# A change to a kernel

A Trainium2 kernel in raw Bass. Each change is traced through the code before it is run; then its result is given, and at the end why.

## The inputs

From the reference program:

~~~python
kernel_name = 'mk_gnn_resnorm_d4_gnn_r64_6934a2'
~~~

The reference program's inputs, by name, type and shape:

~~~text
x: float32 [100000, 64]
src: int32 [50000]
dst: int32 [50000]
edge_weight: float32 [50000]
edge_weight1: float32 [50000, 1]
L0_gnn_W0: float32 [6, 64, 128]
L0_gnn_b0: float32 [128]
L0_gnn_W1: float32 [6, 128, 64]
L0_gnn_b1: float32 [64]
L1_gnn_W_sl: float32 [64, 64]
L1_gnn_b_sl: float32 [64]
L1_gnn_W_sr: float32 [64, 64]
L1_gnn_Wg_l: float32 [64, 256]
L1_gnn_bg_l: float32 [256]
L1_gnn_Wg_r: float32 [64, 256]
L1_gnn_bg_r: float32 [256]
L1_gnn_att: float32 [4, 64]
L1_gnn_b_gat: float32 [64]
L1_gnn_gamma: float32 [64]
L1_gnn_beta: float32 [64]
L2_gnn_W: float32 [64, 64]
L2_gnn_root: float32 [64, 64]
L2_gnn_bias: float32 [64]
L3_gnn_W: float32 [64, 256]
L3_gnn_att_src: float32 [4, 64]
L3_gnn_att_dst: float32 [4, 64]
L3_gnn_bias: float32 [256]
L3_gnn_dense_w: float32 [256, 64]
L3_gnn_dense_b: float32 [64]
~~~

## The kernel

This version passes the check below. Parts that the changes do not touch are left out, as marked.

~~~python
import concourse.bass as bass
from concourse import mybir
from concourse.alu_op_type import AluOpType as ALU
from contextlib import ExitStack
F32 = mybir.dt.float32
I32 = mybir.dt.int32
ACT = mybir.ActivationFunctionType
AX = mybir.AxisListType
N = 100000
E = 50000
D = 64
HID = 128
HOPS = 5
HEADS = 4
P = 128
TB = 4
LANES = 4
ROUNDS = -(-E // (P * TB * LANES))
TILES = ROUNDS * LANES * TB
EP = TILES * P
# ... lines 21 to 27 stand in the diff
LOW = -1.0e30
ENGINES = ("sync", "gpsimd", "scalar", "vector", "tensor")
class Steps:
# ... lines 31 to 38 stand in the diff
            if key not in self.sems:
                self.sems[key] = [self.nc.alloc_semaphore(f"done_{key[1]}_{lane}"), 0]
# ... lines 41 to 47 stand in the diff
            return
        waited = False
        r = i + shift
        for a in after:
            l, n, back = a if isinstance(a, tuple) else (lane, a, 0)
            k, upto = self.place[(l, n)]
            value = (r - back) * self.per[k] + (self.base[k] + upto)
            if isinstance(value, int) and value <= 0:
                continue
            eng.wait_ge(self.sems[k][0], value)
            if which in ("gpsimd", "sync"):
                eng.sem_inc(self.sems["waits_" + which][0], 1)
            waited = True
        made = fn(eng, r)
        if dmas:
            assert len(made) == dmas, (name, len(made), dmas)
            for m in made:
                m.then_inc(self.sems[key][0], 16)
# ... lines 66 to 72 stand in the diff
                if not dmas:
                    eng.sem_inc(self.sems[key][0], n)
                else:
                    scratch, source = self.sems["scratch"]
                    at = self.sems["scratch_used"]
                    self.sems["scratch_used"] += 1
# ... lines 79 to 85 stand in the diff
        body, last = [], []
        for l in range(self.lanes):
            m = (l + self.ahead) % self.lanes
            nxt = 1 if l + self.ahead >= self.lanes else 0
# ... lines 90 to 97 stand in the diff
                self.credits[k] = self.per[k]
                self.base[k] += self.per[k]
        block = self.nc.Block()
# ... lines 101 to 117 stand in the diff
                                eng.wait_ge(self.sems[k][0], self.base[k] + self.per[k] * self.rounds)
                program_of(block, which)(program)
        for k in self.base:
            self.sems[k][1] = self.base[k] + self.per[k] * self.rounds
def program_of(block, which):
    return {"sync": block.sync, "gpsimd": block.gpsimd, "scalar": block.scalar,
            "vector": block.vector, "tensor": block.tensor}[which]
def ds(i, n):
    return bass.ds(i, n)
class Line:
    def __init__(self, steps, lane, first=()):
        self.steps, self.lane, self.n, self.after = steps, lane, 0, list(first)
        self.dma = 0
        self.stores = 0
    def _add(self, engine, fn, dmas=0, kind=""):
        self.n += 1
        name = f"{kind}{self.dma}" if dmas else f"s{self.n}"
        self.dma += bool(dmas)
        self.steps.step(self.lane, name, engine, fn, self.after, dmas)
        return name
    def on(self, engine, fn):
        self.after = [self._add(engine, fn)]
    def load(self, fn, dmas):
        self.after = [self._add("sync", fn, dmas, "load")]
    def store(self, fn, dmas=1):
        return self._add("sync", fn, dmas, "store")
def bass_gnn_resnorm(nc, x, src, dst, edge_weight, edge_weight1, W0, b0, W1, b1, W_sl, b_sl, W_sr, Wg_l, bg_l,
                     Wg_r, bg_r, att, b_gat, gamma, beta, L2W, L2root, L2bias, L3W, att_src, att_dst,
                     L3bias, dense_w, dense_b, out):
    stack = ExitStack()
    sems = {"waits_" + e: [nc.alloc_semaphore("waits_" + e), 0] for e in ("gpsimd", "sync")}
    def dram(name, shape, dt=F32):
        return nc.dram_tensor(name, shape, dt, kind="Internal").ap()
    named = {}
    def sb(ctx, name, shape, dt=F32):
        named[name] = named.get(name, 0) + 1
        return ctx.enter_context(nc.sbuf_tensor(f"{name}_{named[name]}", shape, dt))
# ... lines 155 to 157 left out
    place = dram("place_of_node", (CB, 2), I32)
    x0 = dram("x0", (CB, D))
    xc = dram("xc", (EP, D))
    hop = [xc] + [dram(f"hop{k}", (EP, D)) for k in range(1, HOPS + 1)]
    ytab = [dram(f"y{k}", (EP, D)) for k in range(HOPS + 1)]
    utab = [dram(f"u{k}", (EP, D)) for k in range(HOPS)] + [ytab[HOPS]]
    x1, hh, x2, x3 = (dram(n, (CB + EP, D)) for n in ("x1", "h_sage", "x2", "x3"))
    x4 = dram("x4", (CB + EP, D))
    agg = dram("agg", (EP, D))
    hs_t = dram("source_features", (EP, D))
    agg4 = dram("agg_heads", (EP, HEADS * D))
    PS = [stack.enter_context(nc.psum_tensor(f"bank{b}", [P, 512], F32)) for b in range(8)]
    ident = sb(stack, "ident", [P, P])
    ones = sb(stack, "ones_row", [1, P])
    eps_col = sb(stack, "eps_col", [P, 1])
    last_row = sb(stack, "last_row", [P, 1])
    dstc = sb(stack, "dst_of_edge", [P, TILES + 1])
    comb = sb(stack, "row_of_source", [P, TILES], I32)
    posx = sb(stack, "compact_row_of_source", [P, TILES], I32)
    lastx = sb(stack, "row_of_last_edge", [P, TILES], I32)
    scat = sb(stack, "node_to_write", [P, TILES], I32)
    dsti = sb(stack, "dst_index", [P, TILES], I32)
    srci = sb(stack, "src_index", [P, TILES], I32)
# ... lines 181 to 187 stand in the diff
        dst_s.append(sb(stack, f"dst_slot{l}", [P, TB + 1]))
        w_s.append(sb(stack, f"weight_slot{l}", [P, TB]))
        rows.append(sb(stack, f"dst_rows{l}", [P, TB, P], I32))
        M.append(sb(stack, f"same_dst{l}", [P, TB, P]))
        C.append(sb(stack, f"goes_on{l}", [P, TB, P]))
        G.append(sb(stack, f"gathered{l}", [P, TB, 2, D]))
        S.append(sb(stack, f"sums{l}", [P, TB, HEADS * D + HEADS]))
        Z.append(sb(stack, f"work{l}", [P, TB * D]))
    sems["scratch"] = (sb(stack, "credit_scratch", [16, 8 * 64]), x[0:16, 0:8])
    sems["scratch_used"] = 0
    def phase(lanes=1, rounds=1, ahead=0):
        return Steps(nc, sems, lanes, rounds, ahead)
    wts = {}
    with nc.allow_non_contiguous_dma(reason="small weights"):
        with ExitStack() as ctx:
            raw = {}
# ... lines 204 to 210 left out
            w_sb("w00", [P, 2, P])
            w_sb("w10", [P, 2, P])
# ... lines 213 to 232 left out
            big = sb(ctx, "big", [P, CB // P, 2], I32)
            padv = sb(ctx, "padv", [1, 512], I32)
            zero = sb(ctx, "zero", [P, 256])
            def clear(eng, r):
                for t in (*wts.values(), t_gl, t_b3):
                    eng.memset(t[:], 0.0)
                for l in range(LANES):
# ... lines 240 to 246 stand in the diff
                eng.memset(big[:, :, 0], ABSENT)
                eng.memset(big[:, :, 1], 0)
                eng.memset(zero[:], 0.0)
                eng.memset(ones[:], 1.0)
                eng.memset(eps_col[:], EPS)
                return eng.memset(dstc[:, 0:1], -1.0)
            def clear2(eng, r):
                eng.memset(wts["center"][0:D, 0:D], -1.0 / D)
                eng.memset(wts["center"][D:P, D:P], -1.0 / D)
                eng.memset(wts["mean"][0:D, 0:D], 1.0 / D)
                return eng.memset(wts["mean"][D:P, D:P], 1.0 / D)
            ln.on("vector", clear)
            ln.on("vector", clear2)
            def loads(eng, r):
                d = []
                def put(o, i_):
                    d.append(eng.dma_start(o, i_))
# ... lines 264 to 296 left out
                put(t_ad[:, :], att_dst.rearrange("h d -> d h"))
                put(t_b3[:, :], L3bias.rearrange("(h p) -> p h", h=HEADS))
                row = lambda a: a.rearrange("(a n) -> a n", a=1)
                put(row(dst_p[1:E + 1]), row(dst))
                put(row(src_p[0:E]), row(src))
                put(row(w_p[0:E]), row(edge_weight))
                put(row(dst_p[0:1]), padv[0:1, 510:511])
                put(row(dst_p[EP + 1:EP + 2]), padv[0:1, 510:511])
                at = E
                while at < EP:
                    n = min(EP - at, 500)
# ... lines 308 to 322 stand in the diff
                def dma_start(self, o, i_):
                    count[0] += 1
                    return 0
            loads(Fake(), 0)
            ln.load(loads, count[0])
            def iotas(eng, r):
                return eng.affine_select(out=ident[:], in_=ident[:], compare_op=ALU.not_equal, fill=1.0, base=0,
# ... lines 330 to 383 left out
                    e.tensor_scalar(wts["bd_gmean"][sl, sl], t_m[sl, :], q, None, ALU.mult)
# ... lines 385 to 394 left out
    def seg_scan(ln, ctx, tag, vals, outs, go, kind, reverse=False):
# ... lines 396 to 400 left out
        o0, o1, none = (ALU.mult, ALU.add, 0.0) if kind == "sum" else (ALU.add, ALU.max, LOW)
# ... lines 402 to 450 left out
    last = sb(stack, "is_last", [AB, SC])
# ... lines 452 to 454 left out
    with ExitStack() as ctx:
        st = phase()
        ln = Line(st, 0)
# ... lines 458 to 475 left out
        ln.on("gpsimd", lambda e, r: e.iota(ri[:].rearrange("a (g p) -> a g p", g=TB), pattern=[[1, TB], [TB, P]],
                                            base=0, channel_multiplier=SC))
# ... lines 478 to 508 left out
    def fetch(l, cols, weight=None):
# ... lines 510 to 518 left out
    def fetch_all(l, cols, weight=None):
# ... lines 520 to 554 left out
    def block_rows(tab, l, r, w=D, base=0):
        return tab[ds((r * LANES + l) * (TB * P) + base, TB * P), :].rearrange("(p k) d -> p k d", k=TB)
    def sums(st, l, rhs, width, first):
        for k in range(TB):
            def main(e, r, k=k):
                return e.matmul(PS[k][:, 0:width], M[l][:, k, :], rhs(k), start=True, stop=False)
            def carry(e, r, k=k):
                pl = l if k else (l - 1) % LANES
                pk = (k - 1) % TB
                return e.matmul(PS[k][:, 0:width], C[l][96:P, k, :], S[pl][96:P, pk, 0:width], start=False, stop=True)
            prev_lane, back = (l - 1) % LANES, (1 if l == 0 else 0)
            st.step(l, f"main{k}", "tensor", main, (first if k == 0 else []) + [(prev_lane, f"out{k}", back)])
            before = f"out{k - 1}" if k else (prev_lane, f"out{TB - 1}", back)
            st.step(l, f"carry{k}", "tensor", carry, [before])
# ... lines 569 to 575 stand in the diff
                    fetch_all(l, [index], scale), [(l, "store", 1)], early=True)
            st.step(l, "rows", "sync", load_rows(l), [(l, "store", 1)], dmas=1, early=True)
            if add is not None:
                st.step(l, "extra", "sync", lambda e, r, l=l: [e.dma_start(
                    Z[l][:].rearrange("p (k d) -> p k d", k=TB), block_rows(add, l, r))],
                    [(l, "store", 1)], dmas=1, early=True)
            st.step(l, "gather", "gpsimd", gather(l, [(tab, lambda l, k: G[l][:, k, 0, :], 0, top)]), ["fetch"],
                    dmas=TB, early=True)
            st.step(l, "mask", "vector", masks(l, weight is not None), ["fetch", "rows"], early=True)
            sums(st, l, lambda k, l=l: G[l][:, k, 0, :], D, ["mask", "gather"])
            if add is not None:
                st.step(l, "post", "vector", lambda e, r, l=l: e.tensor_tensor(
                    Z[l][:].rearrange("p (k d) -> p k d", k=TB), Z[l][:].rearrange("p (k d) -> p k d", k=TB),
                    S[l][:, :, 0:D], ALU.add), [f"out{TB - 1}", "extra"])
            elif scale is not None:
                st.step(l, "post", "vector", lambda e, r, l=l: e.tensor_tensor(
                    Z[l][:].rearrange("p (k d) -> p k d", k=TB), S[l][:, :, 0:D],
                    w_s[l][:].rearrange("p (k a) -> p k a", a=1).to_broadcast([P, TB, D]), ALU.mult),
                    [f"out{TB - 1}"])
            direct = add is None and scale is None
            st.step(l, "store", "sync", lambda e, r, l=l: [e.dma_start(
# ... lines 597 to 604 stand in the diff
                t0 = r * (LANES * TB) + l * TB
                e.tensor_copy(G[l][:, :, 0, 0:2].bitcast(I32), own[:, ds(t0, TB), :])
                return e.tensor_copy(idx_s[l][:, 0, :], scat[:, ds(t0, TB)])
            st.step(l, "fetch", "vector", fe, [(l, "store_p", 1)], early=True)
            def sc(e, r, l=l):
                return [e.indirect_dma_start(
                    out=place, out_offset=bass.IndirectOffsetOnAxis(ap=idx_s[l][:, 0, k:k + 1], axis=0),
# ... lines 612 to 619 stand in the diff
            st.step(l, "gather2", "gpsimd", gather(l, [
                (place, lambda l, k: G[l][:, k, 1, 0:2].bitcast(I32), 0, N - 1),
                (x, lambda l, k: G[l][:, k, 0, :], 1, N - 1)]), ["fetch"], dmas=2 * TB, early=True)
            def keep(e, r, l=l):
                return e.tensor_copy(found[:, ds(r * (LANES * TB) + l * TB, TB), :], G[l][:, :, 1, 0:2].bitcast(I32))
# ... lines 625 to 631 stand in the diff
            ln = Line(st, 0)
            pf, sf, v = (sb(ctx, n, [P, TILES]) for n in ("pf", "sf", "v"))
            def a(e, r):
                e.tensor_copy(pf[:], found[:, :, 0])
                e.tensor_copy(sf[:], srci[:])
                e.tensor_copy(posx[:], found[:, :, 0])
                return e.tensor_tensor(norm[:], wd[:], found[:, :, 1].bitcast(F32), ALU.mult)
            ln.on("vector", a)
            ln.on("vector", lambda e, r: e.tensor_scalar(v[:], pf[:], float(ABSENT), None, ALU.is_lt))
            ln.on("vector", lambda e, r: e.scalar_tensor_tensor(pf[:], pf[:], float(CB), sf[:], ALU.add, ALU.subtract))
            ln.on("vector", lambda e, r: e.tensor_tensor(pf[:], pf[:], v[:], ALU.mult))
            ln.on("vector", lambda e, r: e.tensor_tensor(comb[:], pf[:], sf[:], ALU.add))
            st.run()
# ... lines 645 to 650 stand in the diff
                (tab, lambda l, k: G[l][:, k, 0, :], 0, CB + EP - 1),
                (tab, lambda l, k: G[l][:, k, 1, :], 1, CB + EP - 1)]), ["fetch"], dmas=2 * TB, early=True)
            st.step(l, "store", "sync", lambda e, r, l=l: [e.dma_start(block_rows(hs_t, l, r), G[l][:, :, 0, :])],
                    ["gather2"], dmas=1)
            pv, bk = (l - 1) % LANES, (1 if l == 0 else 0)
            for k in range(TB):
                def tr(e, r, k=k, l=l):
                    return e.transpose(PS[k][:, 0:P], G[l][:, k, :, :].rearrange("p a d -> p (a d)"), ident[:])
                st.step(l, f"tr{k}", "tensor", tr, (["gather2"] if k == 0 else []) + [(pv, f"cp{k}", bk)])
                st.step(l, f"cp{k}", "scalar", lambda e, r, k=k, l=l: e.copy(M[l][:, k, :], PS[k][:, 0:P]),
# ... lines 661 to 669 left out
                if v2:
# ... lines 671 to 676 left out
                    def rd(e, r, k=k, l=l, zb=zb):
                        t = r * (LANES * TB) + (l * TB + k)
                        return e.tensor_reduce(LG[:, ds(t, 1), :].rearrange("p a h -> p (a h)"),
                                               zb[1][:].rearrange("p (h d) -> p h d", d=D), AX.X, ALU.add)
                    st.step(l, f"rd{k}", "vector", rd, [f"at{k}"])
                else:
                    st.step(l, f"zc{k}", "scalar", lambda e, r, k=k, l=l, zb=zb: e.copy(
                        zb[0][:, 0:2 * HEADS], PS[4 + k][:, 0:2 * HEADS]),
                        [f"z{k}", (l, f"rd{k - 2}", 0) if k >= 2 else (pv, f"rd{k + 2}", bk)])
                    def rd(e, r, k=k, l=l, zb=zb):
                        t = r * (LANES * TB) + (l * TB + k)
                        z = zb[0][:, 0:2 * HEADS]
                        return e.scalar_tensor_tensor(LG[:, ds(t, 1), :].rearrange("p a h -> p (a h)"), z, 0.2, z,
# ... lines 690 to 695 stand in the diff
            ln = Line(st, 0)
            pen = sb(ctx, "pen", [AB, SC])
            a = [sb(ctx, f"smx_a{h}", [AB, SC]) for h in range(HEADS)]
            b = [sb(ctx, f"smx_b{h}", [AB, SC]) for h in range(HEADS)]
            mx = sb(ctx, "smx_m", [P, TILES, HEADS])
            ln.on("vector", lambda e, r: e.tensor_scalar(pen[:], cont[:], -1.0, -LOW, ALU.add, ALU.mult))
            for h in range(HEADS):
                to_scan(ln, h, LG[:, :, h], a[h][:])
            seg_scan(ln, ctx, "m", [x_[:] for x_ in a], [x_[:] for x_ in b], pen[:], "max")
            def only_last(e, r):
                for h in range(HEADS):
                    m = e.tensor_tensor(b[h][:], b[h][:], last[:], ALU.mult)
# ... lines 708 to 712 left out
            ln.on("vector", lambda e, r: e.tensor_tensor(mx[:], mx[:], LG[:, :, HEADS:], ALU.max))
            def sub(e, r):
                e.tensor_tensor(AE[:, :, 0:HEADS], LG[:, :, 0:HEADS], mx[:], ALU.subtract)
                return e.tensor_tensor(AE[:, :, HEADS:], LG[:, :, HEADS:], mx[:], ALU.subtract)
# ... lines 717 to 723 stand in the diff
            O = [sb(ctx, f"heads{l}", [P, TB, HEADS * D]) for l in range(LANES)]
            st = phase(LANES, ROUNDS, ahead=2)
            W = HEADS * D
            for l in range(LANES):
                def fe(e, r, l=l):
                    t0 = r * (LANES * TB) + l * TB
                    e.tensor_copy(ae[l][:], AE[:, ds(t0, TB), :])
                    return e.tensor_copy(dst_s[l][:, :], dstc[:, ds(t0, TB + 1)])
                st.step(l, "fetch", "vector", fe, [(l, "store", 1)], early=True)
                st.step(l, "rows", "sync", load_rows(l), [(l, "store", 1)], dmas=1, early=True)
# ... lines 734 to 754 left out
                def own_term(e, r, l=l):
                    for k in range(TB):
                        m = e.tensor_tensor(
                            O[l][:, k, :].rearrange("p (h d) -> p h d", h=HEADS),
                            G[l][:, k, 1:2, :].to_broadcast([P, HEADS, D]),
                            ae[l][:, k, HEADS:].rearrange("p (h a) -> p h a", a=1).to_broadcast([P, HEADS, D]), ALU.mult)
                    return m
                st.step(l, "own", "vector", own_term, [f"out{TB - 1}"])
                st.step(l, "whole", "vector", lambda e, r, l=l: e.tensor_tensor(O[l][:], O[l][:], S[l][:, :, 0:W], ALU.add),
                        ["own"])
                def share(e, r, l=l, den=den):
                    for k in range(TB):
                        o = O[l][:, k, :].rearrange("p (h d) -> p h d", h=HEADS)
                        m = e.tensor_tensor(o, o, den[:, k, :].rearrange("p (h a) -> p h a", a=1)
                                            .to_broadcast([P, HEADS, D]), ALU.mult)
                    return m
# ... lines 771 to 806 stand in the diff
            def f(e, r):
                for q in range(4):
                    m = e.transpose(bank[0][:, q * P:(q + 1) * P], rowsb[:, q * step + at:q * step + at + P], ident[:])
                return m
            ln.on("tensor", f)
            ln.on("scalar", lambda e, r: e.copy(into, bank[0][:, :]))
        def unturn(into, cols, tab, base):
            def f(e, r):
                for q in range(4):
                    m = e.transpose(bank[0][:, q * P:(q + 1) * P], cols[:, q * P:(q + 1) * P], ident[:])
# ... lines 817 to 820 left out
        def mm(b, pairs):
# ... lines 822 to 826 left out
        def bias(into, b, v):
            ln.on("scalar", lambda e, r: e.activation(into, bank[b][:, :], ACT.Identity, bias=wts[v][:, 0:1]))
        def stt(o, a, s, b, o0, o1):
            ln.on("vector", lambda e, r: e.scalar_tensor_tensor(o, a, s, b, o0, o1))
        def tt(o, a, b, op):
# ... lines 832 to 843 left out
        def sage(o, xT, aT=None):
            mm(1, [(wts["bd_sr"][:], xT)] + ([(wts["bd_sl"][:], aT)] if aT is not None else []))
            bias(o, 1, "v_bsl")
        def gat1(o, xT, pairs):
# ... lines 848 to 856 left out
        def layer2(o, xT, aT=None):
# ... lines 858 to 862 left out
        def layer3(o, xT, pairs):
# ... lines 864 to 866 left out
            tt(a, a, xT, ALU.add)
            norm_to(o, a)
        def heads(stackw):
            g = buf("g", NB * HEADS * D)
            pairs = []
            W = HEADS * D
            for q in range(2):
                for c in range(2):
                    t = buf(f"gt{q}{c}")
                    turn(t, g, step=2 * W, at=q * W + c * P)
                    pairs.append((wts[stackw][:, c, q, :], t))
# ... lines 878 to 917 stand in the diff
            y = buf("y", NB * K6 * D)
            yv = y.rearrange("p (k m d) -> p k m d", k=NB, m=K6)
            ln.load(lambda e, r: [e.dma_start(catv[:, :, m, :], tab[ds((r * 2 + l) * (P * NB), P * NB), :]
                                              .rearrange("(p k) d -> p k d", k=NB)) for m, tab in enumerate(hop)], K6)
            for half in range(2):
                ts = []
                for c in range(3):
                    t = buf(f"t{c}")
                    o["turn"](t, cat[:, half * 4 * K6 * D:], step=K6 * D, at=c * P)
                    ts.append((wts["w0cat"][:, c, :], t))
                o["mm"](1, ts)
                h = buf("a")
                o["bias"](h, 1, "v_b0")
                o["stt"](h, h, 0.01, h, ALU.mult, ALU.max)
                for pair in range(2):
                    def ymm(e, r, pair=pair):
                        for j in range(2):
                            c = pair * 2 + j
                            m = e.matmul(bank[2 + j][:, 0:K6 * D], h[:, c * P:(c + 1) * P],
                                         wts["w1cat"][:].rearrange("p k d -> p (k d)"), start=True, stop=True)
                        return m
                    ln.on("tensor", ymm)
                    def ycp(e, r, pair=pair, half=half):
                        for j in range(2):
                            k = half * 4 + pair * 2 + j
                            m = e.copy(y[:, k * K6 * D:(k + 1) * K6 * D], bank[2 + j][:, 0:K6 * D])
                        return m
                    ln.on("scalar", ycp)
# ... lines 946 to 955 stand in the diff
            if kind == "x1":
                o["load"]([(r1, xc, 0), (r2, utab[0], 0)])
                o["turn"](xT, r1)
                o["turn"](aT, r2)
                ln.on("vector", lambda e, r: e.tensor_scalar(aT, aT, wts["v_b1"][:, 0:1], None, ALU.add))
                o["stt"](aT, aT, 0.01, aT, ALU.mult, ALU.max)
                o["tt"](aT, aT, xT, ALU.add)
                o["norm"](b, aT)
                o["unturn"](buf("o"), b, x1, CB)
            elif kind == "h":
                o["load"]([(r1, x1, CB), (r2, agg, 0)])
                o["turn"](xT, r1)
                o["turn"](aT, r2)
                o["sage"](b, xT, aT)
                o["unturn"](buf("o"), b, hh, CB)
            elif kind == "x3":
                o["load"]([(r1, x2, CB), (r2, agg, 0)])
                o["turn"](xT, r1)
                o["turn"](aT, r2)
                o["layer2"](b, xT, aT)
                o["unturn"](buf("o"), b, x3, CB)
            else:
                g = buf("g", NB * HEADS * D)
                tab, to, w = (x1, x2, "gl_stack") if kind == "x2" else (x3, x4, "g3_stack")
                o["load"]([(r1, tab, CB), (g, agg4, 0)])
                o["turn"](xT, r1)
# ... lines 982 to 988 stand in the diff
        ln.load(lambda e, r: [e.dma_start(out.rearrange("(a n) d -> a (n d)", a=32),
                                          x4[0:N, :].rearrange("(a n) d -> a (n d)", a=32))], 1)
        ln.on("vector", lambda e, r: e.memset(Z[0][:], 0.0))
        st.run()
        st = phase(LANES, ROUNDS, ahead=2)
        for l in range(LANES):
            st.step(l, "fetch", "vector", fetch_all(l, [scat]), [(l, "store_p", 1)], early=True)
            st.step(l, "feats", "sync", lambda e, r, l=l: [e.dma_start(G[l][:, :, 0, :], block_rows(x4, l, r, base=CB))],
                    [(l, "store_p", 1)], dmas=1, early=True)
            def sc(e, r, l=l):
                return [e.indirect_dma_start(
                    out=out, out_offset=bass.IndirectOffsetOnAxis(ap=idx_s[l][:, 0, k:k + 1], axis=0),
# ... lines 1001 to 1028 stand in the diff
        "L1_gnn_W_sl", "L1_gnn_b_sl", "L1_gnn_W_sr", "L1_gnn_Wg_l", "L1_gnn_bg_l", "L1_gnn_Wg_r", "L1_gnn_bg_r",
        "L1_gnn_att", "L1_gnn_b_gat", "L1_gnn_gamma", "L1_gnn_beta", "L2_gnn_W", "L2_gnn_root", "L2_gnn_bias",
        "L3_gnn_W", "L3_gnn_att_src", "L3_gnn_att_dst", "L3_gnn_bias", "L3_gnn_dense_w", "L3_gnn_dense_b"]
def kernel(**inputs):
    import numpy as _np
# ... lines 1034 to 1038 left out
    for name in _INS:
        a = _np.ascontiguousarray(inputs[name])
        arrays[f"in_{name}_dram"] = a
        args.append(nc.dram_tensor(f"in_{name}_dram", a.shape, _mybir.dt.from_np(a.dtype), kind="ExternalInput").ap())
    args.append(nc.dram_tensor("out_0_dram", (N, D), _mybir.dt.float32, kind="ExternalOutput").ap())
# ... lines 1044 to 1046 left out
~~~

## The check

Each version is built for the chip and then run in the instruction-level simulator with its race detector on. The run must end, and the outputs must be finite and agree with the reference within bounds. A version can fail by a data race, a semaphore race, a deadlock, NaN or inf, wrong values, a read of memory that it has not written, or a refusal by the build. The simulator fills memory that was never written with NaN and refuses most reads of bytes that still belong to an earlier tile. The race detector takes semaphore waits and drains, with what follows from them, as order. Queue order serves between TensorE's matmuls and transposes, except in the row-tile case below; on another engine it does not order a compute instruction's write after an earlier compute instruction's read, whatever the distance. It also counts as data races, when nothing orders them, two engines on one PSUM bank and 32-partition quadrant, reads included; two matmuls from different row tiles of one tiling mode into one bank and quadrant; and two Pool instructions in which different Q7 cores both read or both write the same 16 partitions, the cores being counted from each operand's start partition. A wait on an engine's compute instruction covers its earlier compute instructions. Most reads of SBUF or PSUM bytes last written under another tensor's name are refused, padding included.

## Change 1, to the kernel above

~~~diff
--- before.py
+++ after.py
@@ -21,7 +21,9 @@
 AB = EP // (P * TB)
 SC = P * TB
 NB = 8
-CB = -(-N // (P * NB)) * P * NB
+NODE_ROUNDS = 4
+CB = NODE_ROUNDS * ROUNDS * P * NB
+assert CB >= N
 ABSENT = 1 << 20
 NO_NODE = (1 << 17) - 1
 EPS = 1e-5
@@ -31,8 +33,8 @@
     totals = {}
     def __init__(self, nc, sems, lanes, rounds, ahead=0):
         self.nc, self.sems, self.lanes, self.rounds, self.ahead = nc, sems, lanes, rounds, ahead
-        self.list, self.place, self.per, self.base = [], {}, {}, {}
-    def step(self, lane, name, engine, fn, after, dmas=0, early=False):
+        self.list, self.late, self.place, self.per, self.base = [], [], {}, {}, {}
+    def step(self, lane, name, engine, fn, after, dmas=0, early=False, late=False):
         key = (lane, name if dmas else engine)
         amount = 16 * dmas if dmas else 1
         if key not in self.base:
@@ -41,7 +43,8 @@
             self.base[key], self.per[key] = self.sems[key][1], 0
         self.per[key] += amount
         self.place[(lane, name)] = (key, self.per[key])
-        self.list.append((lane, name, engine, fn, after, dmas, early, key))
+        entry = (lane, name, engine, fn, after, dmas, early, key)
+        (self.late if late else self.list).append(entry)
     def emit(self, eng, which, i, s, shift):
         lane, name, engine, fn, after, dmas, early, key = s
         if engine != which:
@@ -66,7 +69,7 @@
         else:
             made.then_inc(self.sems[key][0], 1)
     def credit(self, eng, which):
-        for lane, name, engine, fn, after, dmas, early, key in self.list:
+        for lane, name, engine, fn, after, dmas, early, key in self.list + self.late:
             if engine == which and key in self.credits:
                 n = self.credits[key]
                 del self.credits[key]
@@ -79,7 +82,8 @@
                     eng.dma_start(scratch[:, 8 * at:8 * at + 8], source).then_inc(self.sems[key][0], n)
     def sequence(self):
         if not self.ahead:
-            return [], [(s, 0) for s in self.list], [(s, 0) for s in self.list]
+            whole = [(s, 0) for s in self.list]
+            return [], whole, whole
         early = [[s for s in self.list if s[0] == l and s[6]] for l in range(self.lanes)]
         main = [[s for s in self.list if s[0] == l and not s[6]] for l in range(self.lanes)]
         pre = [(s, 0) for l in range(self.ahead) for s in early[l]]
@@ -90,8 +94,34 @@
             body += [(s, nxt) for s in early[m]] + [(s, 0) for s in main[l]]
             last += [(s, 0) for s in early[m] if not nxt] + [(s, 0) for s in main[l]]
         return pre, body, last
+    @staticmethod
+    def mixed(a, b):
+        if not b:
+            return a
+        both = [((n + 0.5) / len(a), 0, n, x) for n, x in enumerate(a)]
+        both += [((n + 0.5) / len(b), 1, n, x) for n, x in enumerate(b)]
+        return [x for *_, x in sorted(both, key=lambda t: t[:3])]
+    def program(self, eng, which):
+        pre, body, last = self.sequence()
+        late = [(s, 0) for s in self.late]
+        on = lambda steps, n: [(s, d + n) for s, d in steps]
+        R = self.rounds
+        def put(i, steps):
+            for s, d in steps:
+                self.emit(eng, which, i, s, d)
+        put(0, pre)
+        if not late:
+            if R > 1:
+                with eng.Fori(0, R - 1, 1) as i:
+                    put(i, body)
+            put(R - 1, last)
+            return
+        put(0, body)
+        with eng.Fori(0, R - 2, 1) as i:
+            put(i, self.mixed(on(body, 1), late))
+        put(R - 2, self.mixed(on(last, 1), late))
+        put(R - 1, late)
     def run(self):
-        pre, body, last = self.sequence()
         self.credits = {}
         for k in self.base:
             if self.rounds > 1 and self.base[k] < self.per[k]:
@@ -101,17 +131,9 @@
         with block:
             for which in ENGINES:
                 def program(eng, which=which):
-                    mine = any(s[2] == which for s in self.list)
-                    if mine:
+                    if any(s[2] == which for s in self.list + self.late):
                         self.credit(eng, which)
-                        for s, d in pre:
-                            self.emit(eng, which, 0, s, d)
-                        if self.rounds > 1:
-                            with eng.Fori(0, self.rounds - 1, 1) as i:
-                                for s, d in body:
-                                    self.emit(eng, which, i, s, d)
-                        for s, d in last:
-                            self.emit(eng, which, self.rounds - 1, s, d)
+                        self.program(eng, which)
                     if which == "sync":
                         for k in self.base:
                             if isinstance(k[1], str) and k[1].startswith("store"):
@@ -181,7 +203,7 @@
     norm = sb(stack, "norm_of_edge", [P, TILES])
     rcnt = sb(stack, "one_over_count", [P, TILES])
     LG = sb(stack, "logits", [P, TILES, 2 * HEADS])
-    AE = sb(stack, "exp_edge_self", [P, TILES, 2 * HEADS])
+    AE = LG
     idx_s, dst_s, w_s, rows, M, C, G, S, Z = ([] for _ in range(9))
     for l in range(LANES):
         idx_s.append(sb(stack, f"idx_slot{l}", [P, 2, TB], I32))
@@ -240,7 +262,6 @@
                     for t in (G[l], S[l], w_s[l], Z[l], M[l], C[l]):
                         eng.memset(t[:], 0.0)
                     eng.memset(idx_s[l][:], 0)
-                eng.memset(AE[:], 0.0)
                 eng.memset(LG[:], 0.0)
                 eng.memset(padv[:, 0:510], NO_NODE)
                 eng.memset(padv[0:1, 510:511], -1)
@@ -308,15 +329,14 @@
                     put(row(dst_p[at + 1:at + 1 + n]), padv[0:1, 0:n])
                     at += n
                 pad = EP - E
-                assert pad % P == 0 or True
+                assert (CB - N) % 96 == 0
                 q = 48
                 put(src_p[E:EP].rearrange("(p n) -> p n", p=q), zero[0:q, 0:pad // q].bitcast(I32))
                 put(w_p[E:EP].rearrange("(p n) -> p n", p=q), zero[0:q, 0:pad // q])
                 put(place.rearrange("(p n) w -> p n w", p=P), big[:, :, :])
                 put(x0[0:N, :].rearrange("(a n) d -> a (n d)", a=32), x.rearrange("(a n) d -> a (n d)", a=32))
-                put(x0[N:CB, :].rearrange("(p n) d -> p (n d)", p=CB - N >> 1), zero[0:0 + P, 0:1][0:1, 0:1]) if False else None
-                for k in range((CB - N) // 88):
-                    put(x0[N + 88 * k:N + 88 * (k + 1), :], zero[0:88, 0:D])
+                for k in range((CB - N) // 96):
+                    put(x0[N + 96 * k:N + 96 * (k + 1), :], zero[0:96, 0:D])
                 return d
             count = [0]
             class Fake:
@@ -569,7 +589,7 @@
             st.step(l, f"out{k}", "scalar",
                     lambda e, r, k=k: e.copy(S[l][:, k, 0:width], PS[k][:, 0:width]),
                     [f"carry{k}"] + ([(l, "store", 1)] if k == 0 else []))
-    def edge_sum(tab, top, index, weight, scale, target, add=None):
+    def edge_sum(tab, top, index, weight, scale, target, add=None, beside=()):
         st = phase(LANES, ROUNDS, ahead=2)
         for l in range(LANES):
             st.step(l, "fetch", "vector", fetch_all(l, [index] , weight) if scale is None else
@@ -597,8 +617,13 @@
                 block_rows(target, l, r), S[l][:, :, 0:D] if direct else
                 Z[l][:].rearrange("p (k d) -> p k d", k=TB))],
                 [f"out{TB - 1}"] if direct else ["post"], dmas=1)
-        st.run()
-    def place_nodes():
+        finish(st, beside)
+    def finish(st, beside):
+        with ExitStack() as ctx:
+            for rows_work in beside:
+                rows_work(st, ctx)
+            st.run()
+    def place_nodes(beside=()):
         st = phase(LANES, ROUNDS, ahead=2)
         for l in range(LANES):
             def fe(e, r, l=l):
@@ -612,8 +637,8 @@
                     in_=G[l][:, k, 0, 0:2].bitcast(I32), in_offset=None, bounds_check=N - 1, oob_is_err=False)
                     for k in range(TB)]
             st.step(l, "store_p", "gpsimd", sc, ["fetch"], dmas=TB)
-        st.run()
-    def find_sources():
+        finish(st, beside)
+    def find_sources(beside=()):
         st = phase(LANES, ROUNDS, ahead=2)
         for l in range(LANES):
             st.step(l, "fetch", "vector", fetch_all(l, [srci, dsti]), [(l, "store", 1), (l, "keep", 1)], early=True)
@@ -625,7 +650,7 @@
             st.step(l, "keep", "vector", keep, ["gather2"])
             st.step(l, "store", "sync", lambda e, r, l=l: [e.dma_start(block_rows(xc, l, r), G[l][:, :, 0, :])],
                     ["gather2"], dmas=1)
-        st.run()
+        finish(st, beside)
     def finish_indices():
         with ExitStack() as ctx:
             st = phase()
@@ -645,6 +670,8 @@
     def logits(tab, v2):
         st = phase(LANES, ROUNDS, ahead=2)
         WZ = 2 * HEADS * D
+        ctx = ExitStack()
+        zbuf = [[sb(ctx, f"z{k}{j}", [P, WZ]) for j in range(2)] for k in range(2)]
         for l in range(LANES):
             st.step(l, "fetch", "vector", fetch_all(l, [comb, lastx]), [(l, "store", 1), (l, "tr3", 1)], early=True)
             st.step(l, "gather2", "gpsimd", gather(l, [
@@ -690,6 +717,7 @@
                                                       ALU.mult, ALU.max)
                     st.step(l, f"rd{k}", "vector", rd, [f"zc{k}"])
         st.run()
+        ctx.close()
     def softmax_terms():
         with ExitStack() as ctx:
             st = phase()
@@ -717,7 +745,7 @@
             ln.on("vector", sub)
             ln.on("scalar", lambda e, r: e.activation(AE[:], AE[:], ACT.Exp))
             st.run()
-    def attend(tab, tiny):
+    def attend(tab, tiny, beside=()):
         with ExitStack() as ctx:
             R = [sb(ctx, f"weighted{k}", [P, TB, HEADS * D + HEADS]) for k in range(2)]
             ae = [sb(ctx, f"ae{l}", [P, TB, 2 * HEADS]) for l in range(LANES)]
@@ -771,36 +799,37 @@
                 st.step(l, "share", "vector", share, ["whole", "inv"])
                 st.step(l, "store", "sync", lambda e, r, l=l: [e.dma_start(block_rows(agg4, l, r), O[l][:])],
                         ["share"], dmas=1)
-            st.run()
-    zbuf = [[sb(stack, f"z{k}{j}", [P, 2 * HEADS * D]) for j in range(2)] for k in range(2)]
+            finish(st, beside)
     w4 = [sb(stack, f"den{l}", [P, TB, HEADS]) for l in range(LANES)]
     FC = 4 * P
-    def rows_phase(base, rounds, build):
+    def rows_phase(rounds, build):
         with ExitStack() as ctx:
             st = phase(2, rounds)
-            lines = []
-            for l in range(2):
-                st_l = Steps(nc, sems, 2, rounds)
-                ln = Line(st_l, l)
-                build(ln, l, ctx)
-                stores = [s[1] for s in st_l.list if s[1].startswith("store")]
-                lines.append((st_l.list, stores))
-            for a in range(len(lines[0][0])):
-                for l in range(2):
-                    lane, name, engine, fn, after, dmas, early, key = lines[l][0][a]
-                    if a == 0:
-                        after = [(l, s, 1) for s in lines[l][1]]
-                    st.step(lane, name, engine, fn, after, dmas)
+            add_rows(st, ctx, build, (0, 1), [PS[0:4], PS[4:8]], rounds, False)
             st.run()
-    def make(ln, l, ctx):
-        bank = PS[4 * l:4 * l + 4]
+    def add_rows(st, ctx, build, lanes, banks, rounds, late, feeds=None):
+        lines = []
+        for n, l in enumerate(lanes):
+            own_steps = Steps(nc, sems, len(lanes), rounds)
+            build(Line(own_steps, l), n, ctx, banks[n])
+            lines.append((own_steps.list, [s[1] for s in own_steps.list if s[1].startswith("store")]))
+        for a in range(len(lines[0][0])):
+            for n in range(len(lanes)):
+                lane, name, engine, fn, after, dmas, _, _ = lines[n][0][a]
+                if a == 0:
+                    after = [(lane, s, 1) for s in lines[n][1]] + (feeds(n) if feeds else [])
+                st.step(lane, name, engine, fn, after, dmas, late=late)
+    def make(ln, l, ctx, bank, block=None):
+        if len(bank) == 2:
+            bank = [bank[0], bank[1], bank[0]]
+        block = block or (lambda r: r * 2 + l)
         made = {}
         def buf(name, cols=FC):
             if name not in made:
                 made[name] = sb(ctx, f"{name}_{l}", [P, cols])
             return made[name][:, :]
         def rows_at(tab, r, base):
-            return tab[ds((r * 2 + l) * (P * NB) + base, P * NB), :].rearrange("(p k) d -> p (k d)", k=NB)
+            return tab[ds(block(r) * (P * NB) + base, P * NB), :].rearrange("(p k) d -> p (k d)", k=NB)
         def load(pairs):
             ln.load(lambda e, r: [e.dma_start(b, rows_at(t, r, base)) for b, t, base in pairs], len(pairs))
         def turn(into, rowsb, step=P, at=0):
@@ -878,40 +907,49 @@
             return pairs
         return dict(buf=buf, load=load, turn=turn, unturn=unturn, mm=mm, bias=bias, stt=stt, tt=tt, norm=norm_to,
                     sage=sage, gat1=gat1, layer2=layer2, layer3=layer3, heads=heads, bank=bank, rows_at=rows_at)
-    def dense():
-        def build(ln, l, ctx):
-            o = make(ln, l, ctx)
+    def dense(part, quarter, lane=4):
+        def build(ln, l, ctx, bank):
+            o = make(ln, l, ctx, bank, lambda r: r + quarter * ROUNDS)
             buf = o["buf"]
-            xT, yT, a, b, t = buf("xT"), buf("yT"), buf("a"), buf("b"), buf("tmp")
+            xT, a, b = buf("xT"), buf("a"), buf("b")
             raw = buf("raw")
-            o["load"]([(raw, x0, 0)])
-            o["turn"](xT, raw)
-            for q in range(2):
-                o["mm"](1 + q, [(wts["w00"][:, q, :], xT)])
-                h = (a, b)[q]
-                o["bias"](h, 1 + q, "v_b0")
-                o["stt"](h, h, 0.01, h, ALU.mult, ALU.max)
-            o["mm"](1, [(wts["w10"][:, 0, :], a), (wts["w10"][:, 1, :], b)])
-            o["bias"](a, 1, "v_b1")
-            o["stt"](a, a, 0.01, a, ALU.mult, ALU.max)
-            o["tt"](a, a, xT, ALU.add)
-            o["norm"](yT, a)
-            o["unturn"](buf("o1"), yT, x1, 0)
-            o["sage"](t, yT)
-            o["tt"](b, t, t, ALU.max)
-            o["unturn"](buf("oh"), b, hh, 0)
-            o["gat1"](xT, yT, [(wts["bd_gmean"][:], b)])
-            o["unturn"](buf("o2"), xT, x2, 0)
-            o["layer2"](yT, xT)
-            o["unturn"](buf("o3"), yT, x3, 0)
-            o["layer3"](xT, yT, [(wts["bd_l3"][:], yT)])
-            o["unturn"](buf("o4"), xT, x4, 0)
-        rows_phase(0, CB // (P * NB * 2), build)
+            if part == 0:
+                o["load"]([(raw, x0, 0)])
+                o["turn"](xT, raw)
+                for q in range(2):
+                    o["mm"](1 + q, [(wts["w00"][:, q, :], xT)])
+                    h = (a, b)[q]
+                    o["bias"](h, 1 + q, "v_b0")
+                    o["stt"](h, h, 0.01, h, ALU.mult, ALU.max)
+                o["mm"](1, [(wts["w10"][:, 0, :], a), (wts["w10"][:, 1, :], b)])
+                o["bias"](a, 1, "v_b1")
+                o["stt"](a, a, 0.01, a, ALU.mult, ALU.max)
+                o["tt"](a, a, xT, ALU.add)
+                o["norm"](b, a)
+                o["unturn"](buf("o1"), b, x1, 0)
+                o["sage"](a, b)
+                o["unturn"](buf("o2"), a, hh, 0)
+            elif part == 1:
+                raw2, hT = buf("raw2"), buf("hT")
+                o["load"]([(raw, x1, 0), (raw2, hh, 0)])
+                o["turn"](xT, raw)
+                o["turn"](hT, raw2)
+                o["gat1"](hT, xT, [(wts["bd_gmean"][:], hT)])
+                o["unturn"](buf("o1"), hT, x2, 0)
+            else:
+                o["load"]([(raw, x2, 0)])
+                o["turn"](xT, raw)
+                o["layer2"](b, xT)
+                o["unturn"](buf("o1"), b, x3, 0)
+                o["layer3"](xT, b, [(wts["bd_l3"][:], b)])
+                o["unturn"](buf("o2"), xT, x4, 0)
+        return lambda st, ctx: add_rows(st, ctx, build, (lane,), [PS[2 * lane - 4:2 * lane - 2]],
+                                        ROUNDS, True)
     CR = EP // (P * NB * 2)
     def conv1():
-        def build(ln, l, ctx):
-            o = make(ln, l, ctx)
-            buf, bank = o["buf"], o["bank"]
+        def build(ln, l, ctx, bank):
+            o = make(ln, l, ctx, bank)
+            buf = o["buf"]
             K6 = HOPS + 1
             cat = buf("cat", NB * K6 * D)
             catv = cat.rearrange("p (k m d) -> p k m d", k=NB, m=K6)
@@ -946,10 +984,10 @@
             ln.store(lambda e, r: [e.dma_start(tab[ds((r * 2 + l) * (P * NB), P * NB), :]
                                                .rearrange("(p k) d -> p k d", k=NB), yv[:, :, m, :])
                                    for m, tab in enumerate(ytab)], K6)
-        rows_phase(0, CR, build)
+        rows_phase(CR, build)
     def compact(kind):
-        def build(ln, l, ctx):
-            o = make(ln, l, ctx)
+        def build(ln, l, ctx, bank):
+            o = make(ln, l, ctx, bank)
             buf = o["buf"]
             xT, aT, a, b = buf("xT"), buf("aT"), buf("a"), buf("b")
             r1, r2 = buf("raw1"), buf("raw2")
@@ -982,7 +1020,8 @@
                 pairs = o["heads"](w)
                 o["gat1" if kind == "x2" else "layer3"](aT, xT, pairs)
                 o["unturn"](buf("o"), aT, to, CB)
-        rows_phase(CB, CR, build)
+        return lambda st, ctx: add_rows(st, ctx, build, (4, 5), [PS[4:6], PS[6:8]], ROUNDS, True,
+                                        lambda n: [(2 * n, "store", 0), (2 * n + 1, "store", 0)])
     def write_out():
         st = phase()
         ln = Line(st, 0)
@@ -1001,28 +1040,25 @@
                     in_=G[l][:, k, 0, :], in_offset=None, bounds_check=N - 1, oob_is_err=False) for k in range(TB)]
             st.step(l, "store_p", "gpsimd", sc, ["fetch", "feats"], dmas=TB)
         st.run()
-    place_nodes()
-    find_sources()
+    place_nodes([dense(0, 0)])
+    find_sources([dense(0, 1), dense(0, 2, lane=5)])
     finish_indices()
+    parts = [dense(0, 3)] + [dense(part, quarter) for part in (1, 2) for quarter in range(4)]
     for k in range(HOPS):
-        edge_sum(hop[k], EP - 1, posx, norm, None, hop[k + 1])
+        edge_sum(hop[k], EP - 1, posx, norm, None, hop[k + 1], beside=[parts.pop(0)])
     conv1()
     for k in range(HOPS - 1, -1, -1):
-        edge_sum(utab[k + 1], EP - 1, posx, norm, None, utab[k], add=ytab[k])
-    dense()
-    compact("x1")
-    edge_sum(x1, CB + EP - 1, comb, None, rcnt, agg)
-    compact("h")
+        edge_sum(utab[k + 1], EP - 1, posx, norm, None, utab[k], add=ytab[k],
+                 beside=[parts.pop(0) if k else compact("x1")])
+    assert not parts
+    edge_sum(x1, CB + EP - 1, comb, None, rcnt, agg, beside=[compact("h")])
     logits(hh, True)
     softmax_terms()
-    attend(hh, 0.0)
-    compact("x2")
-    edge_sum(x2, CB + EP - 1, comb, None, rcnt, agg)
-    compact("x3")
+    attend(hh, 0.0, beside=[compact("x2")])
+    edge_sum(x2, CB + EP - 1, comb, None, rcnt, agg, beside=[compact("x3")])
     logits(x3, False)
     softmax_terms()
-    attend(x3, 1e-16)
-    compact("x4")
+    attend(x3, 1e-16, beside=[compact("x4")])
     write_out()
     stack.close()
 _INS = ["x", "src", "dst", "edge_weight", "edge_weight1", "L0_gnn_W0", "L0_gnn_b0", "L0_gnn_W1", "L0_gnn_b1",
~~~

### Trace

1. The diff, in order.
 - `CB = NODE_ROUNDS * ROUNDS * P * NB`: node table rows.
 - `Steps`: a second list `late`, with `credit`, `mixed` and `program` changed; rounds are peeled and late steps trail by one round.
 - `AE = LG`, and the AE memset goes.
 - Zero fill of `x0` in 96-row pieces.
 - `finish` and `beside` added to `edge_sum`, `place_nodes`, `find_sources` and `attend`.
 - `zbuf` moves from the stack into `logits`.
 - `add_rows`; `make` takes banks, with two banks mapped to three names.
 - `dense` split into three parts by four quarters, on lane 4 or 5.
 - `compact` runs late on lanes 4 and 5, banks 4 to 7, with `feeds`.
 - Call order at the end.

2. Sizes. ROUNDS = ceil(50000/2048) = 25, TILES = 400, EP = 51200. CB = 4·25·1024 = 102400, which is ≥ 100000. CB − N = 2400 = 25·96, so the assert holds and 25 DMAs fill rows 100000 to 102399 from `zero[0:96, 0:D]`, inside [128, 256]. `big` is [128, 800, 2], and `place` as 128 by 800 matches. Pad is 1200 = 48·25. All of x0 is written before `dense` reads it.

3. `program` by hand, R = 25. `put(0, body)` issues main round 0 and the early steps of round 1 for wrapping lanes. The loop i = 0..22 issues main i+1 and late i. Then `put(23, mixed(on(last, 1), late))` gives main 24 and late 23, and `put(24, late)` gives late 24. The largest early round in the loop is 22+1+1 = 24. Every round occurs exactly once. Without late steps the old loop of 24 and a last remain, so conv1, logits and write_out keep their form.

4. Could the engines deadlock by interleaving differently? `mixed` orders the complete lists of all engines, and `emit` filters afterwards, so each engine follows one global order. Both lists keep their internal order: (n+0.5)/len grows with n. A late step waits on earlier late steps of its round, on its own stores one round back, or on main stores of round i, issued one trip before. Main steps never wait on late ones. Every wait points backwards.

5. Do symbolic waits at i = 0 go negative? Late round 0 waits `(lane, store, 1)`, value −per + base + upto. `run` adds `per` to base when base < per, and `credit` now walks `self.list + self.late`, so lanes 4 and 5 get their credit. After one phase base is 26·per of that phase, above any later small `per`. Credit DMAs use `8 * at` in 64 slots: about 28 names on lanes 0 to 3 plus a handful on lanes 4 and 5, under 64. Closed.

6. Feeds. Compact lane n reads rows (2r+n)·1024 for 1024 rows. Main lane l stores (4r+l)·512 for 512 rows. So lane n needs main lanes 2n and 2n+1, as written in `[(2 * n, "store", 0), (2 * n + 1, "store", 0)]`. The wait is base + 16(r+1). Can a store of round r+1 fill it early? `out0` waits `(l, "store", 1)`, or the fetch and rows do, so the r+1 store cannot start before store r has finished. The full count therefore means the data landed, the rule the Trainium skill states in "DMA: Bandwidth & Descriptors".

7. Late buffers. A `Line` chains each step on the previous one; stores stand outside the chain. `add_rows` makes the first load of the next round wait for every store of the lane, so `o1`, `o2` and `raw` are not overwritten early. `o1` and `o2` are distinct names, so the second unturn does not overwrite a buffer still being stored. Buffers of two dense parts in `find_sources` share n = 0 in the name, yet `sb` numbers them apart. `run` keeps the end-of-phase waits on all `store` keys, lanes 4 and 5 included, because they are in `self.base`.

8. PSUM. Main sums use `PS[k]`, k = 0..3. Lane 4 has `PS[4:6]`, lane 5 `PS[6:8]`. `logits` uses `PS[4 + k]`, but nothing runs beside it. Does `[bank[0], bank[1], bank[0]]` collide? Dense part 0 uses banks 0, 1 and 2 in a serial chain, and the `bias` copy empties bank 1 or 2 before the next matmul. The norm and gat1 bodies are left out; whether they hold names 0 and 2 at once is not shown. The collision rule of "PSUM — Partial Sum Buffer" is per bank and quadrant, and the main sums, lane 4 and lane 5 share no bank with one another.

9. `AE = LG`. `sub` reads LG[0:4] and writes the same elements, then LG[4:8] likewise; mx was complete a step before. The instruction is elementwise with identical addresses. Exp then works in place as earlier. Does a scan transfer still read LG? Its results pass through the scans into mx before `sub`, so it is over. In the second pass `logits` rewrites all eight columns through `LG[:, ds(t, 1), :]` after attend's block has ended. LG keeps its memset.

10. Dense data flow. Parts: (0,0) beside place_nodes, (0,1) and (0,2) beside find_sources, then the list (0,3), (1,0..3), (2,0..3): nine entries, five popped in the hop loop and four for k = 4..1, so `assert not parts` holds. Part 1 reads x1 and hh, part 2 reads x2, each from earlier phases. Quarters cover blocks 0 to 99 by `r + quarter * ROUNDS`. Block 99 ends at row 102400 = CB, below the compact area.

11. Aliases. `gat1(hT, xT, [(.., hT)])` writes the buffer its pair reads, and `layer3(xT, b, ..)` takes `b` as its input. The printed end of `layer3` adds into `a` and writes `o` last by `norm_to(o, a)`. The bodies of gat1 and norm_to are left out, so a hidden scratch named `b` cannot be tested here.

12. Compact next to its producer. x1 reads utab[0] while edge_sum writes it under feeds and gathers utab[1]. h reads agg and x1, writes hh; the gather reads x1. x2 reads agg4 and x1 and writes x2, while attend reads hh. x3 and x4 follow the same shape. No DRAM rows overlap without a wait.

13. Space. AE (12800 bytes) and, outside logits, zbuf (8192) leave the stack. Attend adds about 8320 + 16384 + 512 next to two compact lanes, each with `g` of 8192 and over ten 2048-byte buffers. The weights and norm scratch are left out, so the total cannot be formed; the peak could lie close to 208 KiB.

14. Weighing. No printed line yields a fault. The riskiest new access is the late load of agg, agg4 or utab[0] while the main lanes still store, closed by `feeds` with the one-round lag. What remains is the unseen SBUF total beside attend and the unseen norm and gat1 scratch. The forecast is a pass, with a build refusal for space as the first alternative.

Verdict before the run: it passes the check (chance of passing: 73 in 100).

### Result

The version passed the check.

## Why change 1 passed

A near version produced NaN or inf:

~~~text
NonfiniteError: x3 has 1408 nan elements, 17.1875% of the runs that the gather moves
~~~

From that version to this one (the hunks that bear on the fault; 3 others are left out):

~~~diff
--- before.py
+++ after.py
@@ -621,8 +621,8 @@
     def finish(st, beside):
         with ExitStack() as ctx:
-            if beside is not None:
-                beside(st, ctx)
+            for rows_work in beside:
+                rows_work(st, ctx)
             st.run()
-    def place_nodes(beside=None):
+    def place_nodes(beside=()):
         st = phase(LANES, ROUNDS, ahead=2)
         for l in range(LANES):
@@ -908,5 +908,5 @@
         return dict(buf=buf, load=load, turn=turn, unturn=unturn, mm=mm, bias=bias, stt=stt, tt=tt, norm=norm_to,
                     sage=sage, gat1=gat1, layer2=layer2, layer3=layer3, heads=heads, bank=bank, rows_at=rows_at)
-    def dense(part, quarter):
+    def dense(part, quarter, lane=4):
         def build(ln, l, ctx, bank):
             o = make(ln, l, ctx, bank, lambda r: r + quarter * ROUNDS)
@@ -944,5 +944,6 @@
                 o["layer3"](xT, b, [(wts["bd_l3"][:], b)])
                 o["unturn"](buf("o2"), xT, x4, 0)
-        return lambda st, ctx: add_rows(st, ctx, build, (4,), [PS[4:6]], ROUNDS, True)
+        return lambda st, ctx: add_rows(st, ctx, build, (lane,), [PS[2 * lane - 4:2 * lane - 2]],
+                                        ROUNDS, True)
     CR = EP // (P * NB * 2)
     def conv1():
@@ -1040,22 +1041,23 @@
             st.step(l, "store_p", "gpsimd", sc, ["fetch", "feats"], dmas=TB)
         st.run()
-    dense_parts = [dense(part, quarter) for part in range(3) for quarter in range(4)]
-    place_nodes(dense_parts.pop(0))
-    find_sources(dense_parts.pop(0))
+    place_nodes([dense(0, 0)])
+    find_sources([dense(0, 1), dense(0, 2, lane=5)])
     finish_indices()
+    parts = [dense(0, 3)] + [dense(part, quarter) for part in (1, 2) for quarter in range(4)]
     for k in range(HOPS):
-        edge_sum(hop[k], EP - 1, posx, norm, None, hop[k + 1], beside=dense_parts.pop(0))
+        edge_sum(hop[k], EP - 1, posx, norm, None, hop[k + 1], beside=[parts.pop(0)])
     conv1()
-    for k in range(HOPS - 1, 0, -1):
-        edge_sum(utab[k + 1], EP - 1, posx, norm, None, utab[k], add=ytab[k], beside=dense_parts.pop(0))
-    edge_sum(utab[1], EP - 1, posx, norm, None, utab[0], add=ytab[0], beside=compact("x1"))
-    edge_sum(x1, CB + EP - 1, comb, None, rcnt, agg, beside=compact("h"))
+    for k in range(HOPS - 1, -1, -1):
+        edge_sum(utab[k + 1], EP - 1, posx, norm, None, utab[k], add=ytab[k],
+                 beside=[parts.pop(0) if k else compact("x1")])
+    assert not parts
+    edge_sum(x1, CB + EP - 1, comb, None, rcnt, agg, beside=[compact("h")])
     logits(hh, True)
     softmax_terms()
-    attend(hh, 0.0, beside=compact("x2"))
-    edge_sum(x2, CB + EP - 1, comb, None, rcnt, agg, beside=compact("x3"))
+    attend(hh, 0.0, beside=[compact("x2")])
+    edge_sum(x2, CB + EP - 1, comb, None, rcnt, agg, beside=[compact("x3")])
     logits(x3, False)
     softmax_terms()
-    attend(x3, 1e-16, beside=compact("x4"))
+    attend(x3, 1e-16, beside=[compact("x4")])
     write_out()
     stack.close()
~~~

The place most easily broken is the schedule of dense parts. The code needs all twelve (three parts by four quarters), because `x1`, `hh`, `x2`, `x3` and `x4` are Internal DRAM tables and each quarter writes 25 · 1024 = 25600 of the 102400 node rows.

The near version built twelve entries but popped one in `place_nodes`, one in `find_sources`, five in the hop loop and four for `k` = 4 to 1. That is eleven, so `dense(2, 3)` never ran, and rows 76800 to 102399 of `x3` and `x4` were never written. The simulator keeps unwritten memory as NaN. The message names `x3` in a gather: 1408 elements are 22 rows of 64, and 22 of 128 is 17.1875%. The first failing gather is likely that of `logits(x3, False)`.

Here `find_sources([dense(0, 1), dense(0, 2, lane=5)])` takes two parts, the second on lane 5 with `PS[2 * lane - 4:2 * lane - 2]`, that is `PS[6:8]`. The count is 1 + 2 + 5 + 4 = 12, and `assert not parts` checks the nine that stand in `parts`. The rule, that every row is written before it is gathered, comes from the check and the message.

The trace in hindsight. The forecast was right. Step 10 decided it: it counted the nine entries of `parts`, five popped by the hop loop and four for `k` = 4 to 1, added the three placed earlier, and tied this to `assert not parts` and to blocks 0 to 99. Step 7 also holds for the two parts sharing `find_sources`. Steps 8, 11 and 13 left doubts on omitted lines: the scratch of norm and gat1, and the SBUF total beside attend. The pass settles these for the build and simulator; a run on a chip is not run. Step 14 ranked the `feeds` lag as the riskiest access, while the near failure concerned part coverage.

To carry over. When whole-table work is cut into parts and handed out to other phases, count the parts built against the phases that take one, and check that every row range is written before the first gather of that table.
